# A change to a kernel

A Trainium2 kernel in raw Bass. Each change is traced through the code before it is run; then its result is given, and at the end why.

## The inputs

From the reference program:

~~~python
kernel_name = 'mk_conv_preact_d2_conv_nchw192_8ced0e'
~~~

The reference program's inputs, by name, type and shape:

~~~text
x: float32 [4, 192, 256, 256]
L0_conv_w_proj: float32 [192, 192]
L0_conv_fft_filter: float32 [192, 1, 1, 8, 5]
L1_conv_conv1_w: float32 [48, 192]
L1_conv_mag_s_w: float32 [16, 16, 3, 3]
L1_conv_mag_s_b: float32 [16]
L1_conv_mag_f_w: float32 [16, 16]
L1_conv_mag_f_b: float32 [16]
L1_conv_mag_w: float32 [16, 16]
L1_conv_mag_b: float32 [16]
L1_conv_pha_w: float32 [16, 16]
L1_conv_pha_b: float32 [16]
L1_conv_conv_0_w: float32 [16, 16]
L1_conv_conv_0_b: float32 [16]
L1_conv_conv_1_w: float32 [16, 16]
L1_conv_conv_1_b: float32 [16]
L1_conv_conv2_w: float32 [192, 48]
~~~

## The kernel

This version passes the check below. Parts that the changes do not touch are left out, as marked.

~~~python
import math
from contextlib import ExitStack
import numpy as np
import concourse.bass as bass
from concourse import mybir
ALU = mybir.AluOpType
ACT = mybir.ActivationFunctionType
F32 = mybir.dt.float32
U8 = mybir.dt.uint8
P = 128
NB, C, SIDE = 4, 192, 256
HC = C // 2
PATCH = 8
STRIPES = SIDE // PATCH
# ... lines 15 to 18 left out
C0 = 16
C1 = 48
BLK = 8
NFREQ = SIDE // 2 + 1
# ... lines 23 to 25 left out
def frft_matrix():
# ... lines 27 to 32 left out
    mid = slice(n_ - 1, 3 * n_ - 2)
# ... lines 34 to 49 left out
def patch_basis():
    y, x = np.meshgrid(np.arange(PATCH), np.arange(PATCH), indexing="ij")
    basis, taps = [], []
    for kx in range(PATCH // 2 + 1):
        for ky in range(PATCH):
# ... lines 55 to 63 left out
            basis.append(np.cos(phase) * norm)
            taps.append(tap)
            if not alone:
                basis.append(np.sin(phase) * norm)
                taps.append(tap)
# ... lines 69 to 71 left out
def constants():
# ... lines 73 to 87 left out
    band = lambda off: (u[:, None] == np.arange(BLK)[None, :] + off).astype(float)
    out = {
# ... lines 90 to 98 left out
        "c_rfft": two_rows(np.concatenate([cos[:, :NFREQ], -sin[:, :NFREQ]], 1)),
        "c_irfft": np.stack([back_re, back_im], 1),
        "c_rep": np.tile(np.eye(C0), (1, BLK)),
        "c_band": np.stack([band(-1), band(0), band(1),
                            (u[:, None] == BLK - 1) * (np.arange(BLK)[None, :] == 0) * 1.0,
                            (u[:, None] == 0) * (np.arange(BLK)[None, :] == BLK - 1) * 1.0], 1),
    }
    return {n: np.ascontiguousarray(v, dtype=np.float32) for n, v in out.items()}
class Core:
# ... lines 108 to 111 left out
    def sbuf(self, stack, name, shape, dtype=F32):
        self.tensors += 1
        return stack.enter_context(self.nc.sbuf_tensor(f"{name}_{self.tensors}", shape, dtype))
    def psum(self, stack, name, shape):
        self.tensors += 1
        return stack.enter_context(self.nc.psum_tensor(f"{name}_{self.tensors}", shape, F32))
# ... lines 118 to 121 left out
def bcast(ap, axis, n):
    shape = list(ap.shape)
    view = ap.unsqueeze(axis)
    return view.to_broadcast(shape[:axis] + [n] + shape[axis:])
# ... lines 126 to 130 left out
class InputNorm:
    def __init__(self, k, st):
# ... lines 133 to 137 left out
        self.pair = k.sbuf(st, "stat_pair", [P, 2])
# ... lines 139 to 158 left out
    def load(self, eng, loaded, m, j, slot):
        eng.wait_ge(self.chunk_done, m * STAT_CHUNKS + j + 1)
        eng.dma_start(self.ring[:, slot, :], self.xv[m, j]).then_inc(loaded[slot], 16)
    def wait_chunk(self, dve, loaded, before, j_half, slot):
        dve.wait_ge(loaded[slot], before * (STAT_CHUNKS // 2 * 16) + j_half * 16 + 16)
    def records(self, j, slot, first, last):
        for r in range(first, last):
# ... lines 166 to 180 left out
    def quarter_spread(self, dve, m):
        v = self.nc.vector
        dve.wait_ge(self.mm, m * 3 + 1)
        v.tensor_copy(self.pair[:, 0:1], self.ps_mean)
        self.link(dve, m, 2, v.tensor_tensor(self.dev[:, :], self.mv[:, 0:1], self.ps_mean, ALU.subtract))
        self.link(dve, m, 3, v.tensor_tensor(self.dev[:, :], self.dev[:, :], self.dev[:, :], ALU.mult))
        self.link(dve, m, AT_PAIR, v.tensor_tensor(self.pair[:, 1:2], self.dev[:, :], self.mv[:, 1:2], ALU.add))
    def pe_channels(self, pe, m):
        pe.wait_ge(self.chain, m * CHAIN + AT_PAIR)
        for h in range(2):
            ins = self.nc.tensor.matmul(self.ps_chan[:, h, :], self.avg_ch[:, h * HC:(h + 1) * HC],
                                        self.pair[:, :], start=True, stop=True)
# ... lines 193 to 220 left out
    def bias(self, dve, m):
        dve.wait_ge(self.mm, m * 3 + 3)
        for h in range(2):
            ins = self.nc.vector.tensor_scalar(self.k.bias0[:, h, bass.ds(m, 1)], self.ps_bias[:, h:h + 1],
                                               self.flat[:, h:h + 1], -1.0, ALU.mult, ALU.mult)
        self.link(dve, m, CHAIN, ins)
def first_statistics(k, norm):
    nc, d = k.nc, k.dram
    with ExitStack() as st:
# ... lines 230 to 237 left out
        with nc.Block() as block:
            @block.sync
            def _(sp):
                with sp.Fori(0, STAT_CHUNKS // 2) as j:
# ... lines 242 to 244 left out
            def _(dve):
                dve.sem_inc(norm.chunk_done, 2)
                with dve.Fori(0, STAT_CHUNKS // 2) as j:
# ... lines 248 to 260 left out
            def _(act):
                for dst, src in loads:
                    act.dma_start(dst, src).then_inc(consts, 16)
# ... lines 264 to 271 left out
def patch_filter(k, norm):
# ... lines 273 to 279 left out
    with ExitStack() as st:
# ... lines 281 to 297 left out
        with nc.Block() as block:
            @block.sync
            def _(sp):
                for slot in range(SLOTS):
                    sp.dma_start(xt[:, slot, :, :], xv[0, slot]).then_inc(loaded[slot], 16)
                def turn(n, i, load_n, load_i):
                    for slot in range(SLOTS):
                        sp.wait_ge(measured, n * GPI + i * BODY + slot * GPS + GPS)
                        sp.dma_start(x1v[n, i * SLOTS + slot], xt[:, slot, :, :]).then_inc(stored[slot], 16)
                        if load_n is not None:
# ... lines 308 to 310 left out
                with sp.Fori(0, NB - 1) as n:
                    with sp.Fori(0, LAST) as i:
                        turn(n, i, n, i + 1)
                    turn(n, LAST, n + 1, 0)
                with sp.Fori(0, LAST) as i:
# ... lines 316 to 320 left out
            def _(pool):
                with pool.Fori(1, NB) as m:
                    with pool.Fori(0, STAT_CHUNKS // 2) as j:
# ... lines 324 to 326 left out
            def _(pe):
# ... lines 328 to 358 left out
                def image(n, more):
# ... lines 360 to 363 left out
                    with pe.Fori(0, STRIPES // SLOTS - 1) as i:
# ... lines 365 to 382 left out
                with pe.Fori(0, NB - 1) as n:
# ... lines 384 to 386 left out
            def _(act):
# ... lines 388 to 395 left out
                def turn(n, i, tail, more):
                    for at in range(BODY):
# ... lines 398 to 402 left out
                        if q >= GPS // 2 and (more or not tail or slot < SLOTS - 1):
# ... lines 404 to 406 left out
                            for piece in (2 * q - GPS, 2 * q - GPS + 1):
                                to_tiles(to, piece)
# ... lines 409 to 414 left out
                with act.Fori(0, NB - 1) as n:
                    with act.Fori(0, LAST) as i:
                        turn(n, i, False, True)
                    turn(n, LAST, True, True)
                with act.Fori(0, LAST) as i:
# ... lines 420 to 422 left out
            def _(dve):
# ... lines 424 to 431 left out
                def add_x(n, g, at):
                    dve.wait_ge(o_made, n * GPI + g + 1 + O_MADE)
                    slot, q = at // GPS % SLOTS, at % GPS
                    for h in range(2):
                        part = xt[:, slot, h, :].rearrange("c (y x) -> c y x", y=PATCH)[:, :, q * COLS:(q + 1) * COLS]
                        ins = nc.vector.scalar_tensor_tensor(
                            out=part, in0=o_ps[:, h, :].rearrange("c (y x) -> c y x", y=PATCH),
                            scalar=k.bias0[:, h, bass.ds(n, 1)], in1=part, op0=ALU.add, op1=ALU.add)
# ... lines 440 to 447 left out
                def ahead(n, i, at):
                    if isinstance(i, int):
                        chunk, part = at // 2, at % 2
                        pieces = ((0, 3), (3, 6))[part]
                        if chunk >= SLOTS:
                            return
                    else:
                        chunk, part = at // GPS, at % GPS
                        pieces = ((0, 2), (2, 3), (3, 5), (5, 6))[part]
                    if part == 0:
                        norm.wait_chunk(dve, norm.loaded_ahead, n, i * (SLOTS // 2) + chunk // 2, chunk % 2)
                    norm.records(i * SLOTS + chunk, chunk % 2, *pieces)
                def image(n, more):
                    times_filter(n, 0, 0)
                    with dve.Fori(0, STRIPES // SLOTS - 1) as i:
# ... lines 463 to 489 left out
                with dve.Fori(0, NB - 1) as n:
# ... lines 491 to 495 left out
def mixing_weights(k):
    nc, d = k.nc, k.dram
    N_SMALL = TAPS + 3
    with ExitStack() as st:
# ... lines 500 to 502 left out
        first = k.sbuf(st, "conv1_first", [C0, C])
# ... lines 504 to 509 left out
        band = k.sbuf(st, "band", [P, 5, BLK])
# ... lines 511 to 536 left out
        loads = [(conv_s[:, :, :], d["mag_s_w"].rearrange("m c a b -> m c (a b)")),
                 (mag_t[:, :], d["mag_w_t"]), (mag_f[:, :], d["mag_f_w"]), (first[:, :], d["conv1_w"][0:C0, :]),
# ... lines 539 to 545 left out
        with nc.Block() as block:
            @block.sync
            def _(sp):
                for dst, src in loads:
                    sp.dma_start(dst, src).then_inc(consts, 16)
# ... lines 551 to 556 left out
            def _(dve):
# ... lines 558 to 604 left out
                def place(dst, small_index, band_index):
                    return v.tensor_tensor(dst.rearrange("p (u o) -> p u o", u=BLK),
                                           bcast(wide[:, small_index, :], 1, BLK),
                                           bcast(band[:, band_index, :], 2, C0), ALU.mult)
                for dy in range(3):
                    link(place(k.mix[:, IN_BLOCK + dy, :], dy * 3 + 1, 1))
                    for dx in (0, 2):
                        link(place(part[:, :], dy * 3 + dx, dx))
                        link(v.tensor_tensor(k.mix[:, IN_BLOCK + dy, :], k.mix[:, IN_BLOCK + dy, :], part[:, :],
                                             ALU.add))
                    link(place(k.mix[:, FROM_PREV + dy, :], dy * 3 + 0, 3))
                    link(place(k.mix[:, FROM_NEXT + dy, :], dy * 3 + 2, 4))
                for i in range(3):
                    link(place(k.mix[:, OUTER + i, :], TAPS + i, 1))
# ... lines 619 to 629 left out
            def _(pe):
# ... lines 631 to 640 left out
                for h in range(2):
                    ins = t.matmul(ps_w0[:, h, :], first[:, h * HC:(h + 1) * HC], conv0_t[:, :], start=True, stop=True)
# ... lines 643 to 661 left out
def give_credits(k):
    d = k.dram
    tables = ((k.frft, "c_frft"), (k.ifrft, "c_ifrft"), (k.dft, "c_dft"), (k.irfft, "c_irfft"), (k.eye, "c_eye"))
    with k.nc.Block() as block:
        @block.sync
        def _(sp):
            tabled = k.sem("tables_loaded")
            for table, name in tables:
                sp.dma_start(table[(slice(None),) * len(table.shape)], d[name]).then_inc(tabled, 16)
# ... lines 671 to 691 left out
def rows_and_output(k, rn, on):
    nc, d = k.nc, k.dram
    F, R = 2 * SIDE, 2 * NFREQ
# ... lines 695 to 697 left out
    with ExitStack() as st:
        if rn is not None:
# ... lines 700 to 704 left out
            r_sb = k.sbuf(st, "rows_r", [P, 2, R])
# ... lines 706 to 710 left out
            stage = [(f_sb, f_ps, F), (r_sb, r_ps, R), (i_sb, i_ps, SIDE)]
        if on is not None:
# ... lines 713 to 727 left out
        rows_v = [d[name].rearrange("n (s y) c f -> n s (y c) f", y=PATCH) for name in ("t_f", "t_r", "r_0")]
# ... lines 729 to 731 left out
        with nc.Block() as block:
            @block.sync
            def _(sp):
                if rn is not None:
                    sp.dma_start(rfft[:, :, :], d["c_rfft"]).then_inc(consts, 16)
                with sp.Fori(0, TURNS) as i:
                    for slot in range(SLOTS):
                        if rn is not None:
                            sp.wait_ge(conv_made, rn * STRIPES + i * SLOTS + slot + 1 - SLOTS + CONV_MADE)
                            sp.dma_start(xt[:, slot, :, :], x1v[rn, i * SLOTS + slot]).then_inc(loaded[slot], 16)
                        if on is not None:
# ... lines 743 to 753 left out
            def _(pe):
# ... lines 755 to 761 left out
                def conv1(i, slot, other=None):
# ... lines 763 to 765 left out
                    for y in range(PATCH):
# ... lines 767 to 773 left out
                        if other is not None and y < SUMS:
# ... lines 775 to 789 left out
                if rn is None:
                    with pe.Fori(0, TURNS) as i:
# ... lines 792 to 794 left out
                else:
                    pe.wait_ge(consts, rn * 16 + 16)
                    conv1(0, 0)
                    with pe.Fori(0, LAST) as i:
                        for slot in range(SLOTS):
                            conv1(i + (slot + 1) // SLOTS, (slot + 1) % SLOTS, None if on is None else (i, slot))
                            rows(i, slot)
                    for slot in range(SLOTS):
                        if slot + 1 < SLOTS:
                            conv1(LAST, slot + 1, None if on is None else (LAST, slot))
                        elif on is not None:
# ... lines 806 to 809 left out
            def _(dve):
# ... lines 811 to 826 left out
                if rn is None:
                    with dve.Fori(0, TURNS) as i:
                        for slot in range(SLOTS):
                            sums(i, slot)
                else:
                    move_conv1(0, 0)
                    with dve.Fori(0, LAST) as i:
                        for slot in range(SLOTS):
                            if on is not None:
                                sums(i, slot)
                            move_conv1(i + (slot + 1) // SLOTS, (slot + 1) % SLOTS)
                    for slot in range(SLOTS):
                        if on is not None:
# ... lines 840 to 843 left out
            def _(act):
                with act.Fori(0, TURNS) as i:
                    for slot in range(SLOTS):
                        if on is not None:
# ... lines 848 to 852 left out
                        if rn is not None:
                            s = rn * STRIPES + i * SLOTS + slot
                            act.wait_ge(rows_made, s + 1 + ROWS_MADE)
                            for b, (sb, ps, w) in enumerate(stage):
# ... lines 857 to 860 left out
                            for b, (sb, ps, w) in enumerate(stage):
                                act.dma_start(rows_v[b][rn, i * SLOTS + slot],
                                              sb[:, slot % 2, :]).then_inc(stored[b][slot % 2], 16)
                if rn is not None:
                    for b in range(3):
                        for slot in range(2):
                            act.wait_ge(stored[b][slot], rn * (8 * STRIPES) + 8 * STRIPES + STORED)
                if on is not None:
                    for slot in range(SLOTS):
                        act.wait_ge(o_stored[slot], on * (TURNS * 32) + TURNS * 32 + O_STORED)
                act.sem_inc(k.sem("r_in_dram"), 1)
N_F = 33
N_R = 17
F_RUNS = ((0, 5, 0), (5, 23, LO), (28, 4, HI), (32, 1, SIDE - BLK))
R_LAST = NFREQ - BLK
IN_LAST = HI - (LO + 22 * BLK)
OUT_LAST = LO - 4 * BLK
MAGIC = 1.5 * 2.0**23
TURN = 6.2831850
FRFT, DFT, IFRFT, IRFFT = range(4)
def paired(eng, first, count, body):
    if count > 2:
        with eng.Fori(0, count // 2) as i:
            for p in range(2):
                body(i * 2 + p, (first + p) % 2)
    else:
        for j in range(count // 2 * 2):
            body(j, (first + j) % 2)
    if count % 2:
        body(count - 1, (first + count - 1) % 2)
def spectra(k, n):
    nc, d = k.nc, k.dram
    COLS_A_F, COLS_A_R, COLS_C_F, COLS_C_R = 0, N_F, N_F + N_R, N_F + N_R + STRIPES
    N_COLS = N_F + N_R + 2 * STRIPES
    N_ROOT = N_F + N_R + STRIPES
# ... lines 896 to 902 stand in the diff
        mag = k.sbuf(st, "magnitude", [P, N_F, SIDE])
        half_tan = k.sbuf(st, "half_tangent", [P, N_F, SIDE])
        left = k.sbuf(st, "real_negative", [P, N_F, SIDE], U8)
        frft, ifrft, dft, irfft, eye = k.frft, k.ifrft, k.dft, k.irfft, k.eye
        quarter, ones = k.quarter, k.ones
        cols = k.sbuf(st, "cols", [P, 2, 2, 2, P])
        squares = k.sbuf(st, "squares", [P, 2, 2 * SIDE])
        angle = k.sbuf(st, "half_angle", [P, 2, SIDE])
        work = k.sbuf(st, "work", [P, SIDE])
        phase = k.sbuf(st, "phase", [P, 2, SIDE])
        mixed_mag = k.sbuf(st, "mixed_mag", [P, SIDE])
        turns = k.sbuf(st, "turns", [P, SIDE])
        whole = k.sbuf(st, "whole_turns", [P, SIDE])
        rest = k.sbuf(st, "rest", [P, 2, 2, SIDE])
        wave = k.sbuf(st, "wave", [P, 2, 2, SIDE])
        flat = wave
        flip = k.sbuf(st, "flipped", [P, 2, 2, 2, P])
        out_sb = k.sbuf(st, "out_rows", [P, 2, 2 * SIDE])
        cols_ps = k.psum(st, "ps_cols", [P, 2, 2 * SIDE])
        mix_ps = k.psum(st, "ps_mix", [P, 2, 2, SIDE])
# ... lines 923 to 929 stand in the diff
            S(n) for n in ("angled", "phased", "mixed", "turned", "waved", "formed", "flipped", "spread",
                           "backed", "rowed"))
        chain_phase, chain_turn = S("chain_phase"), S("chain_turn")
        lifted, halved = S("lifted"), S("halved")
        sent = [S("sent0"), S("sent1")]
        nyquist_sent = S("nyquist_sent")
        MADE, FREED, LIFTED, HALVED, PHASED, MIXED, TURNED, WAVED, FLIPPED, BACKED, SPREAD, ROWED, FORMED, SENT = (
            CREDIT["c_" + s] for s in ("made", "freed", "lifted", "halved", "phased", "mixed", "turned", "waved", "flipped", "backed",
                                       "spread", "rowed", "formed", "sent0"))
        plane_f = lambda h: plane[:, h, :].rearrange("p (c r w) -> p r w c", c=C0, r=2)
        plane_back = lambda h: mag[:, 0:STRIPES, :].rearrange("p b x -> p (b x)").rearrange(
            "p (c r w) -> p r w c", c=C0, r=2)
        plane_r = lambda h: plane[:, h, 0:C0 * 2 * NFREQ].rearrange("p (c r w) -> p r w c", c=C0, r=2)
        flat_f = d["w_f"].rearrange("n u c f -> n (u c) f")
# ... lines 944 to 950 stand in the diff
        with nc.Block() as block:
            @block.sync
            def _(sp):
# ... lines 954 to 969 stand in the diff
                        store(22, 1, hi=IN_LAST * C0)
                    elif first == 28:
                        paired(sp, 28, 4, store)
                    else:
                        store(0, 0, lo=(HI + 4 * BLK - u0) * C0)
                def store_r(j, slot):
                    sp.wait_ge(rowed, n * N_MIX + N_F + j + 1 + ROWED)
                    sp.dma_start(flat_r[n, bass.ds(j * (BLK * C0), P), :], out_sb[:, slot, :]).then_inc(sent[slot], 16)
                sp.wait_ge(rowed, n * N_MIX + N_F + 1 + ROWED)
                sp.dma_start(flat_r[n, 0:P, 0:SIDE], out_sb[:, 1, 0:SIDE]).then_inc(sent[1], 16)
                sp.dma_start(flat_r[n, C0:P, SIDE:2 * SIDE], out_sb[C0:P, 1, SIDE:2 * SIDE]).then_inc(nyquist_sent, 16)
                paired(sp, N_F + 1, N_R - 2, lambda j, slot: store_r(j + 1, slot))
                sp.wait_ge(rowed, n * N_MIX + N_MIX + ROWED)
                sp.dma_start(flat_r[n, 0:C0, SIDE:2 * SIDE], out_sb[P - C0:P, 1, 0:SIDE]).then_inc(sent[1], 16)
                def store_c(j, slot):
# ... lines 985 to 1001 stand in the diff
                        src = source(h)[:, :, bass.ds(pos, BLK), :]
                        if h == 0:
                            ins = nc.gpsimd.tensor_tensor(dst, src, bcast(bcast(ones[:, :], 1, BLK), 1, 2), ALU.mult)
                        else:
# ... lines 1006 to 1012 stand in the diff
                paired(pool, COLS_C_R, STRIPES, lambda j, slot: stage(n, COLS_C_R + j, slot, plane_back, 1, j * BLK, 4))
            @block.tensor
            def _(pe):
                mm = nc.tensor.matmul
                wide = {FRFT: (frft, SIDE, 0), DFT: (dft, 3 * SIDE, 2 * SIDE), IFRFT: (ifrft, SIDE, 0)}
                def columns(n, number, slot, transform):
                    pe.wait_ge(staged, n * N_COLS + number + 1)
                    if transform in (FRFT, DFT):
                        pe.wait_ge(lifted, n * N_MIX + number - 1 + LIFTED)
                    else:
                        pe.wait_ge(freed, n * N_C + (number - N_MIX) - 1 + FREED)
                    if transform == IRFFT:
                        for ri in range(2):
                            ins = mm(cols_ps[:, slot, 0:SIDE], cols[:, slot, 0, ri, :], irfft[:, ri, :],
                                     start=(ri == 0), stop=(ri == 1))
                    else:
                        table, re, im = wide[transform]
                        for h in range(2):
                            for ri, at in enumerate((re, im)):
# ... lines 1032 to 1038 stand in the diff
                    if kind in ("first", "inner", "last"):
                        rows = IN_LAST * C0 if kind == "last" else P
                        terms = [(rows, IN_BLOCK, b)]
                        if kind != "first":
                            terms.append((P, FROM_PREV, b - 1))
                        if kind != "last":
# ... lines 1045 to 1050 stand in the diff
                        for lo, hi in ((0, LO), (HI, SIDE)):
                            mm(out(lo, hi), k.mix[:, OUTER, :], mag[:, b, lo:hi], start=True, stop=True)
# ... lines 1053 to 1062 stand in the diff
                        for ri in range(2):
# ... lines 1064 to 1069 stand in the diff
                        for ri, at in enumerate((re, im)):
                            ins = mm(back_ps[:, :], flip[:, slot, h, ri, :], table[:, h, at:at + 2 * SIDE],
                                     start=(h + ri == 0), stop=(h + ri == 2))
                    ins.then_inc(backed, 1)
# ... lines 1074 to 1080 stand in the diff
                step_f(5, 1, "first")
# ... lines 1082 to 1096 stand in the diff
                paired(pe, COLS_C_F, STRIPES, lambda j, slot: columns(n, COLS_C_F + j, slot, IFRFT))
                paired(pe, COLS_C_R, STRIPES, lambda j, slot: columns(n, COLS_C_R + j, slot, IRFFT))
            @block.scalar
            def _(act):
                a = nc.scalar.activation
                def root(n, number, slot, dst, out=None, j=None):
                    act.wait_ge(made, n * N_COLS + number + 1 + MADE)
                    if out is None:
                        act.wait_ge(halved, n * N_MIX + number - 1 + HALVED)
                    a(squares[:, slot, :], cols_ps[:, slot, :], ACT.Square).then_inc(squared, 1)
                    if out is None:
                        a(flat[:, slot, :, :], cols_ps[:, slot, :].rearrange("p (r x) -> p r x", r=2),
                          ACT.Copy).then_inc(lifted, 1)
                    else:
                        act.wait_ge(sent[slot], sent_before(n, out, j, slot))
                    act.wait_ge(added, n * N_ROOT + number + 1)
                    if out is None:
                        act.wait_ge(lifted, n * N_MIX + number + 1 + LIFTED)
                        a(squares[:, slot, SIDE:2 * SIDE], flat[:, slot, 0, :], ACT.Abs)
                    a(dst, squares[:, slot, 0:SIDE], ACT.Sqrt).then_inc(rooted, 1)
                def half_angle(n, b, slot, base):
                    act.wait_ge(phased, n * N_MIX + base + b - 1 + PHASED)
                    a(angle[:, slot, :], half_tan[:, b, :], ACT.Arctan).then_inc(angled, 1)
                def waves(n, b, slot):
                    act.wait_ge(turned, n * N_MIX + b + 1 + TURNED)
                    act.wait_ge(flipped, n * N_MIX + b - 1 + FLIPPED)
                    a(wave[:, slot, 0, :], rest[:, slot, 1, :], ACT.Sin, scale=-TURN, bias=quarter[:, :])
                    a(wave[:, slot, 1, :], rest[:, slot, 0, :], ACT.Sin, scale=TURN).then_inc(waved, 1)
                def move_flip(n, b, slot):
                    act.wait_ge(flipped, n * N_MIX + b + 1 + FLIPPED)
                    act.wait_ge(backed, n * N_MIX + b - 1 + BACKED)
                    a(flip[:, slot, :, :, :], flip_ps[:, :, :, :], ACT.Copy).then_inc(spread, 1)
                def move_back(n, base, j, slot, nyquist=False):
                    act.wait_ge(backed, n * N_MIX + base + j + 1 + BACKED)
                    act.wait_ge(sent[slot], sent_before(n, base, j, slot))
                    if nyquist:
                        act.wait_ge(nyquist_sent, n * 16 + 16)
                    a(out_sb[:, slot, :], back_ps[:, :], ACT.Copy).then_inc(rowed, 1)
                for first, count, u0 in F_RUNS:
                    paired(act, first, count,
                           lambda j, slot: root(n, first + j, slot, mag[:, first + j, :]))
                def turn_f(b, slot, ahead=True):
                    waves(n, b, slot)
                    move_back(n, 0, b - 1, 1 - slot)
# ... lines 1141 to 1147 stand in the diff
                half_angle(n, 2, 0, 0)
                move_flip(n, 0, 0)
                paired(act, 1, 30, lambda j, slot: turn_f(j + 1, slot))
                turn_f(31, 1, False)
                turn_f(32, 0, False)
# ... lines 1153 to 1162 stand in the diff
                    if ahead:
                        half_angle(n, j + 2, slot, N_F)
                    move_flip(n, N_F + j, slot)
                half_angle(n, 0, 1, N_F)
                half_angle(n, 1, 0, N_F)
                waves(n, N_F, 1)
# ... lines 1169 to 1175 stand in the diff
                move_back(n, N_F, 16, 1, nyquist=True)
                def root_back(j, slot):
                    root(n, COLS_C_F + j, slot, out_sb[:, slot, 0:SIDE], out=OUT_C_F, j=j)
                for j in range(2):
                    root_back(j, j)
                act.wait_ge(mixed, n * N_MIX + N_MIX + MIXED)
# ... lines 1182 to 1190 stand in the diff
                def add_squares(n, number, slot):
                    dve.wait_ge(squared, n * N_ROOT + number + 1)
                    v.tensor_tensor(squares[:, slot, 0:SIDE], squares[:, slot, 0:SIDE],
                                    squares[:, slot, SIDE:2 * SIDE], ALU.add).then_inc(added, 1)
                def negative(n, number, slot, b):
                    dve.wait_ge(lifted, n * N_MIX + number + 1 + LIFTED)
                    v.tensor_scalar(left[:, b, :], flat[:, slot, 0, :], 0.0, None, ALU.is_lt)
                def polar(n, number, slot, b, more=True):
                    dve.wait_ge(rooted, n * N_ROOT + number + 1)
                    dve.wait_ge(halved, n * N_MIX + number + HALVED)
                    link = n * (2 * N_MIX) + number * 2
                    v.scalar_tensor_tensor(out=work[:, :], in0=squares[:, slot, SIDE:2 * SIDE], scalar=1e-30,
                                           in1=mag[:, b, :], op0=ALU.max, op1=ALU.add).then_inc(chain_a, 1)
                    if more:
                        add_squares(n, number + 1, 1 - slot)
                    dve.wait_ge(chain_a, link + 1)
                    v.reciprocal(work[:, :], work[:, :]).then_inc(chain_a, 1)
                    if more:
                        negative(n, number + 1, 1 - slot, b + 1)
                    dve.wait_ge(chain_a, link + 2)
                    v.tensor_tensor(half_tan[:, b, :], flat[:, slot, 1, :], work[:, :],
                                    ALU.mult).then_inc(halved, 1)
                def polar_all(n, first, count):
                    add_squares(n, first, first % 2)
                    negative(n, first, first % 2, 0)
                    paired(dve, first, count - 1, lambda j, slot: polar(n, first + j, slot, j))
                    polar(n, first + count - 1, (first + count - 1) % 2, count - 1, more=False)
                def full_angle(n, b, slot, base):
                    dve.wait_ge(angled, n * N_MIX + base + b + 1)
                    dve.wait_ge(mixed, n * N_MIX + base + b - 1 + MIXED)
                    dve.wait_ge(phased, n * N_MIX + base + b + PHASED)
                    link = (n * N_MIX + base + b) * 3
# ... lines 1223 to 1231 left out
                    v.scalar_tensor_tensor(out=phase[:, slot, :], in0=angle[:, slot, :], scalar=2.0,
                                           in1=work[:, :], op0=ALU.mult, op1=ALU.add).then_inc(phased, 1)
                def turn_of(n, b, slot, row):
                    dve.wait_ge(mixed, n * N_MIX + b + 1 + MIXED)
                    dve.wait_ge(waved, n * N_MIX + b - 1 + WAVED)
                    dve.wait_ge(formed, n * N_MIX + b + FORMED)
                    link = (n * N_MIX + b) * 3
                    if row is None:
                        v.tensor_scalar(mixed_mag[:, :], mix_ps[:, slot, 0, :],
                                        k.mix_bias[:, B_FOURIER:B_FOURIER + 1], None, ALU.add)
                        shift = k.mix_bias[:, B_FOURIER_TURNS:B_FOURIER_TURNS + 1]
                    else:
                        v.tensor_tensor(mixed_mag[:, :], mix_ps[:, slot, 0, :], k.bias_row[:, row, :], ALU.add)
                        shift = k.mix_bias[:, B_ANGLE:B_ANGLE + 1]
                    v.tensor_scalar(turns[:, :], mix_ps[:, slot, 1, :], 1 / (2 * math.pi), shift, ALU.mult,
                                    ALU.add).then_inc(chain_turn, 1)
                    dve.wait_ge(chain_turn, link + 1)
                    v.tensor_scalar(whole[:, :], turns[:, :], MAGIC, MAGIC, ALU.add,
                                    ALU.subtract).then_inc(chain_turn, 1)
                    dve.wait_ge(chain_turn, link + 2)
                    v.tensor_tensor(rest[:, slot, 0, :], turns[:, :], whole[:, :],
                                    ALU.subtract).then_inc(chain_turn, 1)
                    dve.wait_ge(chain_turn, link + 3)
                    v.scalar_tensor_tensor(out=rest[:, slot, 1, :], in0=rest[:, slot, 0, :], scalar=-1.0,
                                           in1=rest[:, slot, 0, :], op0=ALU.mult, op1=ALU.max).then_inc(turned, 1)
                def form(n, b, slot):
                    dve.wait_ge(waved, n * N_MIX + b + 1 + WAVED)
                    v.tensor_tensor(wave[:, slot, :, :], wave[:, slot, :, :], bcast(mixed_mag[:, :], 1, 2),
                                    ALU.mult).then_inc(formed, 1)
                def turn(n, base, j, slot, row, ahead=True):
                    turn_of(n, base + j, slot, row)
                    form(n, base + j, slot)
# ... lines 1264 to 1269 stand in the diff
                paired(dve, 5, 23, lambda j, slot: turn(n, 0, j + 5, slot, 0))
                paired(dve, 28, 3, lambda j, slot: turn(n, 0, j + 28, slot, 1))
# ... lines 1272 to 1277 stand in the diff
                turn(n, N_F, 14, 1, None, ahead=True)
                turn(n, N_F, 15, 0, None, ahead=False)
                turn(n, N_F, 16, 1, None, ahead=False)
                def sum_squares(j, slot):
                    dve.wait_ge(squared, n * N_ROOT + COLS_C_F + j + 1)
                    v.tensor_tensor(squares[:, slot, 0:SIDE], squares[:, slot, 0:SIDE],
                                    squares[:, slot, SIDE:2 * SIDE], ALU.add).then_inc(added, 1)
# ... lines 1285 to 1295 stand in the diff
        k.mix2 = k.sbuf(k.stack, "mix_conv2", [2 * C1, 3, P])
        k.mix = k.sbuf(k.stack, "mix", [P, TAPS + 3, P])
        k.mix_bias = k.sbuf(k.stack, "mix_bias", [P, 5])
        k.bias_row = k.sbuf(k.stack, "bias_row", [P, 2, SIDE])
        k.w1 = k.sbuf(k.stack, "w_conv1", [HC, NB, 2, C1])
        k.conv1_row = k.sbuf(k.stack, "conv1_row", [P, NB, C1])
        k.quarter = k.sbuf(k.stack, "quarter_turn", [P, 1])
        k.ones = k.sbuf(k.stack, "ones_channels", [P, C0])
        with ExitStack() as first:
            k.basis = k.sbuf(first, "basis", [P, 2, P])
            k.avg_c = k.sbuf(first, "avg_group", [HC, HC])
            k.gain = k.sbuf(first, "gain", [P, C])
            k.w_proj = k.sbuf(first, "w_proj", [HC, NB, 2, C])
            k.bias0 = k.sbuf(first, "bias0", [HC, 2, NB])
            k.x1_recs = k.sbuf(first, "x1_recs", [HC, NB, 2, STRIPES, QUADS, 6])
            with ExitStack() as both:
                norm = InputNorm(k, both)
                first_statistics(k, norm)
                patch_filter(k, norm)
            mixing_weights(k)
        k.frft = k.sbuf(k.stack, "frft", [P, 2, 3 * SIDE])
        k.ifrft = k.sbuf(k.stack, "ifrft", [P, 2, 3 * SIDE])
        k.dft = k.sbuf(k.stack, "dft", [P, 2, 5 * SIDE])
        k.irfft = k.sbuf(k.stack, "irfft", [P, 2, SIDE])
        k.eye = k.sbuf(k.stack, "eye", [P, P])
        give_credits(k)
        rows_and_output(k, 0, None)
        with nc.Fori(0, NB - 1) as n:
            spectra(k, n)
            rows_and_output(k, n + 1, n)
        spectra(k, NB - 1)
# ... lines 1327 to 1339 left out
SCRATCH = {
    "x1": [NB, C, SIDE, SIDE],
    "t_f": [NB, SIDE, C0, 2 * SIDE], "t_r": [NB, SIDE, C0, 2 * NFREQ],
    "w_f": [NB, SIDE, C0, 2 * SIDE], "w_r": [NB, P, C0, 2 * SIDE],
    "r_0": [NB, SIDE, C0, SIDE], "r_f": [NB, SIDE, C0, SIDE], "r_r": [NB, SIDE, C0, SIDE],
}
def kernel(**inputs):
# ... lines 1347 to 1351 left out
    dram = {n: nc.dram_tensor(n, a.shape, mybir.dt.from_np(a.dtype), kind="ExternalInput").ap()
            for n, a in arrays.items()}
    for n, shape in SCRATCH.items():
        dram[n] = nc.dram_tensor(n, shape, F32).ap()
    dram["out"] = nc.dram_tensor("out", [NB, C, SIDE, SIDE], F32, kind="ExternalOutput").ap()
# ... lines 1357 to 1359 left out
~~~

## The check

Each version is built for the chip and then run in the instruction-level simulator with its race detector on. The run must end, and the outputs must be finite and agree with the reference within bounds. A version can fail by a data race, a semaphore race, a deadlock, NaN or inf, wrong values, a read of memory that it has not written, or a refusal by the build. The simulator fills memory that was never written with NaN and refuses most reads of bytes that still belong to an earlier tile. The race detector takes semaphore waits and drains, with what follows from them, as order. Queue order serves between TensorE's matmuls and transposes, except in the row-tile case below; on another engine it does not order a compute instruction's write after an earlier compute instruction's read, whatever the distance. It also counts as data races, when nothing orders them, two engines on one PSUM bank and 32-partition quadrant, reads included; two matmuls from different row tiles of one tiling mode into one bank and quadrant; and two Pool instructions in which different Q7 cores both read or both write the same 16 partitions, the cores being counted from each operand's start partition. A wait on an engine's compute instruction covers its earlier compute instructions. Most reads of SBUF or PSUM bytes last written under another tensor's name are refused, padding included.

## Change 1, to the kernel above

~~~diff
--- before.py
+++ after.py
@@ -896,7 +896,7 @@
     N_MIX = N_F + N_R
     N_C = 2 * STRIPES
     OUT_C_F, OUT_C_R = N_MIX, N_MIX + STRIPES
-    N_OUT = N_MIX + 2 * STRIPES
+    N_OUT = N_MIX + STRIPES + STRIPES // 2
     assert N_COLS % 2 == 0 and N_MIX % 2 == 0 and N_OUT % 2 == 0
     with ExitStack() as st:
         plane = k.sbuf(st, "plane", [P, 2, C0 * 2 * SIDE])
@@ -923,7 +923,7 @@
         flip_ps = k.psum(st, "ps_flip", [P, 2, 2, P])
         back_ps = k.psum(st, "ps_back", [P, 2 * SIDE])
         S = lambda name: k.sem("c_" + name)
-        plane_in = S("plane_in")
+        first_in, plane_in = S("first_in"), S("plane_in")
         staged, made, squared, added, rooted, freed, chain_a = (
             S(n) for n in ("staged", "made", "squared", "added", "rooted", "freed", "chain_a"))
         angled, phased, mixed, turned, waved, formed, flipped, spread, backed, rowed = (
@@ -944,7 +944,16 @@
         flat_r = d["w_r"].rearrange("n u c f -> n (u c) f")
         rows_f = d["r_f"].rearrange("n y c x -> n (y c) x")
         rows_r = d["r_r"].rearrange("n y c x -> n (y c) x")
+        PIECES_T_R, PIECES_W_F, PIECES_W_R = 4, 8, 4
+        FIRST_W = 64
+        THERE = [0, 32]
+        for pieces in (PIECES_T_R, PIECES_W_F, PIECES_W_R):
+            THERE.append(THERE[-1] + 16 * pieces)
         half_rows = lambda name, n: d[name][n].rearrange("(h u) c f -> u h (c f)", h=2)
+        def load_piece(eng, dst, src, piece, pieces, width):
+            size = C0 // pieces * width
+            at = (slice(None),) * (len(src.shape) - 1) + (bass.ds(piece * size, size),)
+            eng.dma_start(dst[at], src[at]).then_inc(plane_in, 16)
         def sent_before(n, out, j, slot):
             p = (slot - out) % 2
             return n * (N_OUT // 2 * 16) + (j - p) * 8 + (out + p - slot) // 2 * 16 + SENT
@@ -954,16 +963,21 @@
                 def rows_out(n, out, j, slot, dst, lo=0, hi=P):
                     sp.dma_start(dst, out_sb[lo:hi, slot, 0:dst.shape[-1]]).then_inc(sent[slot], 16)
                 sp.wait_ge(made, n * N_COLS + MADE)
-                sp.dma_start(plane[:, :, :], half_rows("t_f", n)).then_inc(plane_in, 16)
+                for lo, hi in ((0, FIRST_W), (FIRST_W, SIDE)):
+                    for h in range(2):
+                        sp.dma_start(plane[:, h, :].rearrange("p (f w) -> p f w", w=SIDE)[:, :, lo:hi],
+                                     half_rows("t_f", n)[:, h].rearrange("p (f w) -> p f w", w=SIDE)[:, :, lo:hi]
+                                     ).then_inc(first_in if lo == 0 else plane_in, 16)
                 sp.wait_ge(made, n * N_COLS + COLS_A_R + MADE)
-                sp.dma_start(plane[:, :, 0:C0 * 2 * NFREQ], half_rows("t_r", n)).then_inc(plane_in, 16)
                 for first, count, u0 in F_RUNS:
                     def store(j, slot, first=first, u0=u0, lo=0, hi=P):
                         b = first + j
                         sp.wait_ge(rowed, n * N_MIX + b + 1 + ROWED)
                         rows_out(n, b, 0, slot, flat_f[n, bass.ds((u0 + j * BLK) * C0 + lo, hi - lo), :], lo, hi)
                     if first == 0:
-                        paired(sp, 0, 4, store)
+                        for j in range(4):
+                            load_piece(sp, plane, half_rows("t_r", n), j, PIECES_T_R, 2 * NFREQ)
+                            store(j, j % 2)
                         store(4, 0, hi=OUT_LAST * C0)
                     elif first == 5:
                         paired(sp, 5, 22, store)
@@ -985,17 +999,21 @@
                     sp.wait_ge(rooted, n * N_ROOT + COLS_C_F + j + 1)
                     sp.dma_start(rows_f[n, bass.ds(j * P, P), :], out_sb[:, slot, 0:SIDE]).then_inc(sent[slot], 16)
                 paired(sp, OUT_C_F, STRIPES, store_c)
-                def store_cr(j, slot):
-                    sp.wait_ge(freed, n * N_C + STRIPES + j + 1 + FREED)
-                    sp.dma_start(rows_r[n, bass.ds(j * P, P), :], out_sb[:, slot, 0:SIDE]).then_inc(sent[slot], 16)
-                paired(sp, OUT_C_R, STRIPES, store_cr)
+                def store_cr(pair, slot):
+                    sp.wait_ge(freed, n * N_C + STRIPES + pair * 2 + 2 + FREED)
+                    sp.dma_start(rows_r[n, bass.ds(pair * (2 * P), 2 * P), :].rearrange("(b p) x -> p b x", b=2),
+                                 out_sb[:, slot, :].rearrange("p (b x) -> p b x", b=2)).then_inc(sent[slot], 16)
+                paired(sp, OUT_C_R, STRIPES // 2, store_cr)
                 for slot in range(2):
                     sp.wait_ge(sent[slot], n * (N_OUT // 2 * 16) + N_OUT // 2 * 16 + SENT)
                 sp.sem_inc(S("in_dram"), 1)
             @block.gpsimd
             def _(pool):
                 def stage(n, number, slot, source, halves, pos, planes):
-                    pool.wait_ge(plane_in, n * 64 + planes * 16)
+                    if planes == 0:
+                        pool.wait_ge(first_in, n * 32 + 32)
+                    else:
+                        pool.wait_ge(plane_in, n * THERE[4] + THERE[planes])
                     pool.wait_ge(made, n * N_COLS + number - 1 + MADE)
                     for h in range(halves):
                         dst = cols[:, slot, h, :, :].rearrange("p r (u c) -> p r u c", c=C0)
@@ -1006,7 +1024,8 @@
                             ins = nc.gpsimd.tensor_copy(dst, src)
                     ins.then_inc(staged, 1)
                 for first, count, u0 in F_RUNS:
-                    paired(pool, first, count, lambda j, slot: stage(n, first + j, slot, plane_f, 2, u0 + j * BLK, 1))
+                    paired(pool, first, count, lambda j, slot: stage(n, first + j, slot, plane_f, 2, u0 + j * BLK,
+                                                                          0 if first == 0 else 1))
                 paired(pool, COLS_A_R, 16, lambda j, slot: stage(n, COLS_A_R + j, slot, plane_r, 2, j * BLK, 2))
                 stage(n, COLS_A_R + 16, 1, plane_r, 2, R_LAST, 2)
                 paired(pool, COLS_C_F, STRIPES, lambda j, slot: stage(n, COLS_C_F + j, slot, plane_f, 2, j * BLK, 3))
@@ -1032,7 +1051,7 @@
                                 ins = mm(cols_ps[:, slot, :], cols[:, slot, h, ri, :],
                                          table[:, h, at:at + 2 * SIDE], start=(h + ri == 0), stop=(h + ri == 2))
                     ins.then_inc(made, 1)
-                def mix(n, b, slot, kind, base=0):
+                def mix(n, b, slot, kind, base=0, between=None):
                     pe.wait_ge(phased, n * N_MIX + base + b + 1 + PHASED)
                     pe.wait_ge(turned, n * N_MIX + base + b - 1 + TURNED)
                     out = lambda lo, hi: mix_ps[:, slot, 0, lo:hi]
@@ -1045,6 +1064,8 @@
                             terms.append((P, FROM_NEXT, b + 1))
                         todo = [(r, w + dy, at, dy) for r, w, at in terms for dy in (1, 0, 2)]
                         for i, (r, w, at, dy) in enumerate(todo):
+                            if i == len(todo) // 2:
+                                between()
                             lo, hi = LO + (dy == 0), HI - (dy == 2)
                             mm(out(lo, hi), k.mix[0:r, w, :], mag[0:r, at, lo + dy - 1:hi + dy - 1],
                                start=(i == 0), stop=(i == len(todo) - 1))
@@ -1053,10 +1074,12 @@
                     else:
                         w = FOURIER if kind == "fourier" else OUTER
                         mm(out(0, SIDE), k.mix[:, w, :], mag[:, b, :], start=True, stop=True)
+                        if between is not None:
+                            between()
                     w = FOURIER if kind == "fourier" else ANGLE
                     mm(mix_ps[:, slot, 1, :], k.mix[:, w, :], phase[:, slot, :],
                        start=True, stop=True).then_inc(mixed, 1)
-                def back(n, b, slot, table, re, im):
+                def to_partitions(n, b, slot):
                     pe.wait_ge(formed, n * N_MIX + b + 1 + FORMED)
                     pe.wait_ge(spread, n * N_MIX + b + SPREAD)
                     for h in range(2):
@@ -1064,6 +1087,7 @@
                             ins = nc.tensor.transpose(flip_ps[:, h, ri, :], wave[:, slot, ri, h * P:(h + 1) * P],
                                                       eye[:, :])
                     ins.then_inc(flipped, 1)
+                def back(n, b, slot, table, re, im):
                     pe.wait_ge(spread, n * N_MIX + b + 1 + SPREAD)
                     pe.wait_ge(rowed, n * N_MIX + b + ROWED)
                     for h in range(2):
@@ -1074,7 +1098,7 @@
                 for first, count, u0 in F_RUNS:
                     paired(pe, first, count, lambda j, slot: columns(n, first + j, slot, FRFT))
                 def step_f(b, slot, kind):
-                    mix(n, b, slot, kind)
+                    mix(n, b, slot, kind, between=lambda: to_partitions(n, b - 1, 1 - slot))
                     back(n, b - 1, 1 - slot, ifrft, SIDE, 0)
                 mix(n, 0, 0, "outer")
                 paired(pe, 1, 4, lambda j, slot: step_f(j + 1, slot, "outer"))
@@ -1082,15 +1106,17 @@
                 paired(pe, 6, 21, lambda j, slot: step_f(j + 6, slot, "inner"))
                 step_f(27, 1, "last")
                 paired(pe, 28, 5, lambda j, slot: step_f(j + 28, slot, "outer"))
+                to_partitions(n, N_F - 1, 0)
                 back(n, N_F - 1, 0, ifrft, SIDE, 0)
                 paired(pe, COLS_A_R, 16, lambda j, slot: columns(n, COLS_A_R + j, slot, DFT))
                 columns(n, COLS_A_R + 16, 1, DFT)
                 mix(n, 0, 1, "fourier", base=N_F)
                 def step_r(j, slot):
-                    mix(n, j, slot, "fourier", base=N_F)
+                    mix(n, j, slot, "fourier", base=N_F, between=lambda: to_partitions(n, N_F + j - 1, 1 - slot))
                     back(n, N_F + j - 1, 1 - slot, dft, SIDE, 0)
                 paired(pe, N_F + 1, 15, lambda j, slot: step_r(j + 1, slot))
                 step_r(16, 1)
+                to_partitions(n, N_F + 16, 1)
                 back(n, N_F + 16, 1, dft, SIDE, 0)
                 pe.wait_ge(lifted, n * N_MIX + N_MIX + LIFTED)
                 pe.sem_inc(S("a_is_over"), 1)
@@ -1141,7 +1167,7 @@
                     if ahead:
                         half_angle(n, b + 2, slot, 0)
                     move_flip(n, b, slot)
-                act.wait_ge(halved, n * N_MIX + N_F + HALVED)
+                act.wait_ge(halved, n * N_MIX + 2 + HALVED)
                 half_angle(n, 0, 0, 0)
                 half_angle(n, 1, 1, 0)
                 waves(n, 0, 0)
@@ -1153,10 +1179,11 @@
                 move_back(n, 0, 32, 0)
                 paired(act, COLS_A_R, 16, lambda j, slot: root(n, COLS_A_R + j, slot, mag[:, j, :]))
                 root(n, COLS_A_R + 16, 1, mag[:, 16, :])
-                act.wait_ge(halved, n * N_MIX + N_MIX + HALVED)
+                act.wait_ge(halved, n * N_MIX + N_F + 2 + HALVED)
                 for slot in range(2):
                     act.wait_ge(sent[slot], n * (N_OUT // 2 * 16) + (N_F + 1 - slot) // 2 * 16 + SENT)
-                act.dma_start(plane[:, :, :], half_rows("w_f", n)).then_inc(plane_in, 16)
+                w_f_piece = lambda piece: load_piece(act, plane, half_rows("w_f", n), piece, PIECES_W_F, 2 * SIDE)
+                w_f_piece(0)
                 def turn_r(j, slot, ahead=True, nyquist=True):
                     waves(n, N_F + j, slot)
                     move_back(n, N_F, j - 1, 1 - slot, nyquist=nyquist)
@@ -1169,7 +1196,11 @@
                 half_angle(n, 2, 1, N_F)
                 move_flip(n, N_F, 1)
                 turn_r(1, 0, nyquist=False)
-                paired(act, N_F + 2, 12, lambda j, slot: turn_r(j + 2, slot))
+                w_f_piece(1)
+                with act.Fori(2, PIECES_W_F) as piece:
+                    turn_r(piece * 2 - 2, 1)
+                    w_f_piece(piece)
+                    turn_r(piece * 2 - 1, 0)
                 turn_r(14, 1, ahead=True)
                 turn_r(15, 0, ahead=False)
                 turn_r(16, 1, ahead=False)
@@ -1182,9 +1213,13 @@
                 for slot in range(2):
                     act.wait_ge(sent[slot], n * (N_OUT // 2 * 16) + N_MIX // 2 * 16 + SENT)
                 act.wait_ge(nyquist_sent, n * 16 + 16)
-                act.dma_start(mag[:, 0:STRIPES, :].rearrange("p b x -> p (b x)"),
-                              d["w_r"][n].rearrange("u c f -> u (c f)")).then_inc(plane_in, 16)
-                paired(act, COLS_C_F + 2, STRIPES - 2, lambda j, slot: root_back(j + 2, slot))
+                for piece in range(PIECES_W_R):
+                    load_piece(act, mag[:, 0:STRIPES, :].rearrange("p b x -> p (b x)"),
+                               d["w_r"][n].rearrange("u c f -> u (c f)"), piece, PIECES_W_R, 2 * SIDE)
+                    for j in range(2):
+                        root_back(2 + piece * 2 + j, j)
+                DONE = 2 + 2 * PIECES_W_R
+                paired(act, COLS_C_F + DONE, STRIPES - DONE, lambda j, slot: root_back(j + DONE, slot))
             @block.vector
             def _(dve):
                 v = nc.vector
@@ -1264,6 +1299,7 @@
                     if ahead:
                         full_angle(n, j + 2, slot, base)
                 polar_all(n, 0, N_F)
+                dve.wait_ge(halved, n * N_MIX + N_F + HALVED)
                 full_angle(n, 0, 0, 0)
                 full_angle(n, 1, 1, 0)
                 paired(dve, 0, 5, lambda j, slot: turn(n, 0, j, slot, 1))
@@ -1272,6 +1308,7 @@
                 turn(n, 0, 31, 1, 1, ahead=False)
                 turn(n, 0, 32, 0, 1, ahead=False)
                 polar_all(n, COLS_A_R, N_R)
+                dve.wait_ge(halved, n * N_MIX + N_MIX + HALVED)
                 full_angle(n, 0, 1, N_F)
                 full_angle(n, 1, 0, N_F)
                 paired(dve, N_F, 14, lambda j, slot: turn(n, N_F, j, slot, None))
@@ -1285,11 +1322,13 @@
                     dve.wait_ge(added, n * N_ROOT + COLS_C_F + j + 1)
                     dve.sem_inc(freed, 1)
                 paired(dve, COLS_C_F, STRIPES, sum_squares)
-                def move_row(j, slot):
-                    dve.wait_ge(made, n * N_COLS + COLS_C_R + j + 1 + MADE)
-                    dve.wait_ge(sent[slot], sent_before(n, OUT_C_R, j, slot))
-                    v.tensor_copy(out_sb[:, slot, 0:SIDE], cols_ps[:, slot, 0:SIDE]).then_inc(freed, 1)
-                paired(dve, COLS_C_R, STRIPES, move_row)
+                def move_rows(pair, slot):
+                    for p in range(2):
+                        dve.wait_ge(made, n * N_COLS + COLS_C_R + pair * 2 + p + 1 + MADE)
+                        if p == 0:
+                            dve.wait_ge(sent[slot], sent_before(n, OUT_C_R, pair, slot))
+                        v.tensor_copy(out_sb[:, slot, p * SIDE:(p + 1) * SIDE], cols_ps[:, p, 0:SIDE]).then_inc(freed, 1)
+                paired(dve, OUT_C_R, STRIPES // 2, move_rows)
 def build(nc, dram):
     k = Core(nc, dram)
     with k.stack:
~~~

### Trace

1. Hunks in order.
- `N_OUT` goes from 50+64=114 to 50+32+16=98, which alters every `sent` target.
- `first_in` is a new semaphore; `THERE` and `load_piece` are new.
- SP: the `t_f` load becomes four DMAs (two column ranges × two halves), `t_r` four pieces between stores, and `store_cr` one store per pair.
- Pool: `stage` waits on `first_in` or on `THERE[planes]`.
- PE: `back` is split, and `to_partitions` runs inside `mix`.
- ACT: the `halved` waits are weakened, `w_f` comes in eight pieces and `w_r` in four.
- DVE: two `halved` waits are added and `move_rows` replaces `move_row`.

2. `sent` counts. Per slot and image, F gives 17 on slot 0 and 16 on slot 1. R has 17 stores starting on slot 1: 9 on slot 1 and 8 on slot 0. That makes 25 each. C_F adds 16 each and the pair stores add 8 each, giving 49 = `N_OUT // 2`. The image stride agrees. For `OUT_C_R`=82, `sent_before` gives (82+p-slot)//2*16 = 41*16 for the first pair on each slot, which is 25+16 stores. Pair 2 adds 16. The final wait at 49*16 is met exactly.

3. `plane_in` counts. `THERE` is [0, 32, 96, 224, 288]. The two wide `t_f` pieces give 32, `t_r` 64, `w_f` 128 and `w_r` 64, so 288 per image. Could a later piece fill an earlier wait? `t_r` is issued only after `made` reaches `COLS_A_R`, hence after Pool passed 32. `w_f` comes after ACT's `root(n, COLS_A_R + 16, ...)`, whose `made` wait implies every R stage and so 96. `w_r` follows `root_back(0)` and `root_back(1)`, which need C_F columns staged past 224. The first wait for each of these counts is for the whole sum of what can have been issued; the Trainium skill's DMA page warns that transfers in flight which share a semaphore can fill a partial count.

4. First `t_f` columns. `plane_f` is c, r, w with w=256, so "p (f w)" has f=32. The first pieces hold w 0..63 of every channel and plane. Run one reads u 0..39. Run two may start below 64, but Pool already passed `first_in` in run one, and `plane_in` 32 adds 64..255. The halves and ranges are disjoint. For the next image, SP waits `made` n*N_COLS, so the previous C_F reads of `plane` are over. `first_in` is n*32+32 and has two increments per image.

5. `t_r` over `plane`. Piece size is 4*258=1032, four times 4128 = C0*2*NFREQ. The `made` wait before the loop proves all 33 F columns were multiplied and so staged; no F read is left. SP issues piece 3 after `store(2)`, which waits on `rowed` for three F blocks; those need nothing from `t_r`. No cycle is formed.

6. `w_f` over `plane` with the weaker `halved` wait. Could Pool still be reading `plane_r`? The roots of all 17 R columns precede it on ACT, and the last waits for `made` at `COLS_A_R + 17`; PE needed `staged` for that. The reads are done. In DRAM, `sent` at 17*16 and 16*16 proves all F stores landed. Pieces are 2*512=1024 wide, eight making 8192. The loop's pieces 2..7 run turns 2,3 through 12,13 on slots 1,0, the same twelve turns and slots as the removed `paired`; pieces 0 and 1 are outside.

7. `half_angle` started early. It reads `half_tan` 0 and 1; `halved` +2 covers both, for F and for R. Block 2 waits `phased` for block 0, and DVE reaches `full_angle(0)` only after all of `polar_all` and the new wait for N_F (or N_MIX). Later `half_tan` rows are therefore written. `flat` is `wave`: could `waves` overwrite what `polar` reads? `waves(0)` waits `turned`, which is behind the new DVE `halved` wait. `work`, shared by `polar` and `full_angle`, is ordered by that same wait. `angle` slots keep their `phased` waits.

8. PE split. Does the wait inside `mix(b)` make a cycle? `to_partitions(b-1)` needs `formed` b, from DVE's `form(b-1)`, which needs `waved` of b-1 and `mixed` of b-1. ACT's `waves(b-1)` needs `turned(b-1)` and `flipped` up to b-3; those flips ran in `mix(b-2)`. DVE's `full_angle(b)` was in turn b-2, before. Neither form nor waves of b-1 needs `mixed` of b. `spread` for b-2 comes from ACT's `move_flip(b-2)`, ahead of `waves(b-1)`. For b=5 kind "first" has six products and calls `between` at 3; "inner" has nine and calls at 4. Each calls once. `mix(n, 0, ...)` gets None only in the branch which tests for it.

9. PSUM during the interruption. `mix_ps` is 4 KiB, one bank per slot, and `flip_ps` 2 KiB, its own bank. The skill's PSUM page says a clearing matmul or transpose touches only the bits of its own bank, so the open sum in `mix_ps` survives. The bank's DVE and ACT readers are still kept off by `turned` and `spread`. The tails call `to_partitions` for block 32 slot 0 and R block 16 slot 1 before `back`; all 50 are flipped once.

10. `w_r` pieces. `mag[:, 0:32]` is written after the `mixed` wait N_MIX, both `sent` waits and `nyquist_sent`. Pieces are 2048 wide, four making 8192. `root_back` 2..9 run with slots j, then 10..31 by `paired`; `COLS_C_F`=50 is even, so slots agree. They need `w_f` only, so delaying later pieces behind them cannot block; Pool's C_R waits for 288.

11. `move_rows`. `COLS_C_R`=82 is even, so column pair*2+p sits in `cols_ps` slot p. PE's column j needs `freed` up to j-2; each copy increments it, so p=1 never blocks on its own store. `store_cr` waits 32+pair*2+2, last 64. Destination [128,2,256] matches the source view. The upper half of `out_sb` was last sent in R; `sent` at 41*16 and the `nyquist_sent` wait that precedes `w_r` cover its readers. Full-row DVE reads and PE writes use separate banks.

12. Legality: DMA endpoints are SBUF and DRAM with partitions in dim 0; the `t_f` pieces yield a few hundred descriptors per engine. One semaphore is added and no SBUF. The credit values are in left-out lines; the expressions using them keep their form.

13. Weighing: the riskiest new access is `w_f_piece(0)` into `plane` with only two R blocks halved; `root(n, COLS_A_R + 16, 1, ...)` and its `made` wait close it. The wait inside `mix` closes through `formed` needing only earlier `mixed`. No fault was found, so a pass is expected.

Verdict before the run: it passes the check (chance of passing: 85 in 100).

### Result

The version passed the check.

## Why change 1 passed

A near version failed with a semaphore race:

~~~text
SemaphoreRace: Pool (I-14437) waits for semaphore $176 c_plane_in >= 32, which can be met by SP (I-5662) (incremented it to 16), SP (I-5667) (incremented it to 32) and also by SP (I-5672) (incremented it to 48), SP (I-5677) (incremented it to 64): on hardware the wait may pass after either.
~~~

From that version to this one:

~~~diff
--- before.py
+++ after.py
@@ -924,5 +924,5 @@
         back_ps = k.psum(st, "ps_back", [P, 2 * SIDE])
         S = lambda name: k.sem("c_" + name)
-        plane_in = S("plane_in")
+        first_in, plane_in = S("first_in"), S("plane_in")
         staged, made, squared, added, rooted, freed, chain_a = (
             S(n) for n in ("staged", "made", "squared", "added", "rooted", "freed", "chain_a"))
@@ -947,5 +947,5 @@
         PIECES_T_R, PIECES_W_F, PIECES_W_R = 4, 8, 4
         FIRST_W = 64
-        THERE = [32, 64]
+        THERE = [0, 32]
         for pieces in (PIECES_T_R, PIECES_W_F, PIECES_W_R):
             THERE.append(THERE[-1] + 16 * pieces)
@@ -968,5 +968,5 @@
                         sp.dma_start(plane[:, h, :].rearrange("p (f w) -> p f w", w=SIDE)[:, :, lo:hi],
                                      half_rows("t_f", n)[:, h].rearrange("p (f w) -> p f w", w=SIDE)[:, :, lo:hi]
-                                     ).then_inc(plane_in, 16)
+                                     ).then_inc(first_in if lo == 0 else plane_in, 16)
                 sp.wait_ge(made, n * N_COLS + COLS_A_R + MADE)
                 for first, count, u0 in F_RUNS:
@@ -1011,5 +1011,8 @@
             def _(pool):
                 def stage(n, number, slot, source, halves, pos, planes):
-                    pool.wait_ge(plane_in, n * THERE[4] + THERE[planes])
+                    if planes == 0:
+                        pool.wait_ge(first_in, n * 32 + 32)
+                    else:
+                        pool.wait_ge(plane_in, n * THERE[4] + THERE[planes])
                     pool.wait_ge(made, n * N_COLS + number - 1 + MADE)
                     for h in range(halves):
~~~

The easiest place to break was the split `t_f` load. SP issues the two narrow DMAs and then the two wide ones with no wait between them, so all four can be in flight together. Here the narrow pair counts on its own semaphore, by `.then_inc(first_in if lo == 0 else plane_in, 16)`. Pool's first run waits `pool.wait_ge(first_in, n * 32 + 32)`, the whole of what the image adds to `first_in`. Later runs wait for `plane_in` at 32, exactly the two wide loads.

In the near version all four loads raised `plane_in`, and `THERE = [32, 64]` made the first run wait for 32 out of a possible 64. The message says that this wait "can be met by" I-5662 and I-5667, and also by I-5672 and I-5677. These are likely the narrow pair and the wide pair. Increments from the wide pair could let Pool read narrow columns that had not landed.

The rule comes from the message and from the Trainium skill's DMA page: when DMAs in flight share a semaphore, a partial count does not tell which data has landed. The other `plane_in` waits, at 96, 224 and 288, each equal the full sum issued so far, because each later group is issued only after Pool has passed the earlier wait. The near version's effect on a chip is not run.

The trace in hindsight. The forecast was right. Step 3 decided it: it asked whether a later piece could fill an earlier wait and recounted 32, 96, 224 and 288 as whole sums. Step 4 added that the first run uses `first_in`, with two increments per image. Step 13 ranked `w_f_piece(0)` as riskiest, whereas the near run failed at the split `t_f` load. In the simulator the pass settles the doubts about the flip inside `mix` and the weaker `halved` waits. Step 12 left the credit values open because their lines are left out.

To carry over. When one DMA is split so that a consumer can start on the first part, check that each wait's target counts every increment of that semaphore that is ordered neither after the wait nor after the increments the wait counts. If later parts may be in flight together with the first part at that wait, the first part needs a semaphore of its own.
